# A change to a kernel

A Trainium2 kernel in raw Bass. Each change is traced through the code before it is run; then its result is given, and at the end why.

## The inputs

From the reference program:

~~~python
kernel_name = 'mk_adaln_attn_ffn_d1_seqx_r4_30e63d'
~~~

The reference program's inputs, by name, type and shape:

~~~text
x: float32 [64, 64, 256]
cond_8: float32 [64, 8]
L0_cond_W_base: float32 [256, 256]
L0_cond_b_base: float32 [256]
L0_cond_As: float32 [8, 16, 256]
L0_cond_Bs: float32 [8, 256, 16]
L0_attn_q_w: float32 [256, 256]
L0_attn_k_w: float32 [256, 256]
L0_attn_v_w: float32 [256, 256]
L0_attn_o_w: float32 [256, 256]
L0_attn_cs_w1: float32 [64, 256]
L0_attn_cs_b1: float32 [64]
L0_attn_cs_w2: float32 [16, 64]
L0_attn_cs_b2: float32 [16]
L0_attn_decay_params: float32 [16, 16]
L0_cond2_weight: float32 [8, 256, 256]
L0_cond2_mask: float32 [256, 256]
L0_cond2_bias: float32 [256]
L0_ffn_ln1_g: float32 [256]
L0_ffn_ln1_b: float32 [256]
L0_ffn_ln2_g: float32 [256]
L0_ffn_ln2_b: float32 [256]
L0_ffn_Wq: float32 [256, 256]
L0_ffn_Wk: float32 [256, 256]
L0_ffn_Wv: float32 [256, 256]
L0_ffn_Wo: float32 [256, 256]
L0_ffn_Wg: float32 [256, 8]
L0_ffn_W1: float32 [8, 256, 1024]
L0_ffn_b1: float32 [8, 1024]
L0_ffn_W2: float32 [8, 1024, 256]
L0_ffn_b2: float32 [8, 256]
~~~

## The kernel

This version passes the check below. Parts that the changes do not touch are left out, as marked.

~~~python
import concourse.bass as bass
from concourse import mybir
from contextlib import ExitStack
F32 = mybir.dt.float32
F16 = mybir.dt.float16
BF16 = mybir.dt.bfloat16
U32 = mybir.dt.uint32
I32 = mybir.dt.int32
ALU = mybir.AluOpType
ACT = mybir.ActivationFunctionType
AX_X = mybir.AxisListType.X
P = 128
B, T, D = 64, 64, 256
H, DH = 16, 16
E, R = 8, 16
F = 1024
CH = D // P
FC = F // P
GB = 4
GT = GB * T
NG = B // GB
NT = GT // P
# ... lines 23 to 34 stand in the diff
WE = 2 * D * F // P
W2_AT = WE // 2
W_SCALE = 256.0
DC = 64
# ... lines 39 to 43 left out
def bass_adaln_attn_ffn(nc, x_t, cond_t, w_base, b_base, lora_a, lora_b, wq, wk, wv, wo, cs_w1, cs_b1, cs_w2,
                        cs_b2, decay, c2_w, c2_mask, c2_bias, ln1_g, ln1_b, ln2_g, ln2_b, fq, fk, fv, fo, fg,
                        fw, fb1, fb2, ident_in, pad_ids, out):
    with ExitStack() as ctx:
        def sb(name, shape, dt=F32):
            return ctx.enter_context(nc.sbuf_tensor(name, shape, dt))
# ... lines 50 to 56 stand in the diff
        def carve(shape, dt=F32):
            n = 1
            for k in shape[1:]:
                n *= k
            words = n * (2 if dt in (F16, BF16) else 4) // 4
            a = arena[:, taken[0]:taken[0] + words]
            taken[0] += words
            assert taken[0] <= E * WE
            if dt != F32:
                a = a.bitcast(dt)
            names = "abcdefg"[:len(shape) - 1]
            if len(names) > 1:
                a = a.rearrange(f"p ({' '.join(names)}) -> p {' '.join(names)}", **dict(zip(names[1:], shape[2:])))
            return a
        xs = nc.dram_tensor("rows_by_expert", [NROWS, ROW // 2], I32, kind="Internal").ap()
        w_split = nc.dram_tensor("w_split", [P, E * 2, 2, W2_AT], F16, kind="Internal").ap()
        w_base_s = carve([P, CH, D])
# ... lines 74 to 84 stand in the diff
        cond_all = sb("cond_all", [P, E, B])
        b_base_s = sb("b_base_s", [P, CH])
        cs_b1_s = sb("cs_b1_s", [DC, 1])
        cs_b2_s = sb("cs_b2_s", [P, CH])
# ... lines 89 to 104 left out
        xt = carve([P, CH, GT])
        lora_h = carve([P, GT])
        y0t = carve([P, CH, GT])
        cs_h = carve([P, GT])
        lc = carve([P, CH * GT])
        lam = carve([P, CH * GT])
        lam_first = carve([P, CH * GT])
        cum = carve([P, CH * GT])
        cum_mid = carve([P, CH * GB])
        cum_inv = carve([P, CH * GT])
        v_decay = carve([P, GB, NR * CH, PW])
        k_decay = carve([P, CH, GB, 2, T])
# ... lines 117 to 124 stand in the diff
        q_block = carve([P, CH, GB, NR, T])
        q_pair = carve([P, CH, GB, 2, T], BF16)
# ... lines 127 to 135 stand in the diff
        mv = sb("mv", [P, NT, 2])
        var_e = sb("var_e", [P, NT])
        rstd = sb("rstd", [P, NT])
        row_max = sb("row_max", [P, GB, CH * NR])
# ... lines 140 to 143 left out
        top_i = sb("top_i", [P, NT, 8], U32)
        top_f = sb("top_f", [P, NT, 8])
        ex = sb("ex", [P, NT, E])
        ex_sum = sb("ex_sum", [P, NT])
        two_sum = sb("two_sum", [P, NT])
        pick = sb("pick", [P, NT, 2, E])
# ... lines 150 to 156 stand in the diff
        ones = sb("ones", [P, P])
        picked = sb("picked", [P, NT, E])
        rank = sb("rank", [P, NT, E])
        tot = sb("tot", [P, NT, E])
        before = sb("before", [P, NT + 1, E])
        region0 = sb("region0", [P, E])
        slot = sb("slot", [P, K, NT, E])
        pos_f = sb("pos_f", [P, K, NT])
# ... lines 165 to 179 stand in the diff
        past_n = sb("past_n", [P, NJT, E])
        tile_e = sb("tile_e", [P, NJT])
        tile_first = sb("tile_first", [P, NJT])
        tile_row = sb("tile_row", [P, NJT])
        tile_e_i = sb("tile_e_i", [P, NJT], I32)
        tile_row_i = sb("tile_row_i", [P, NJT], I32)
        ones8 = sb("ones8", [P, E])
        b1_all = sb("b1_all", [P, E, FC])
        b2_f = probs[0:1, :, :, :, :].rearrange("p b c r t -> p (b c r t)")[:, 0:E * D].rearrange("p (e d) -> p e d", e=E)
# ... lines 189 to 199 stand in the diff
                 "xg_made xg_used x1_ready x1_kept z_ready z_kept var_made rstd_made hn_made ht_ready ht_kept "
                 "qb_ready qb_kept kb_ready kb_kept vb_ready vb_kept smax_ready max_kept shift_made st_ready p_kept "
                 "pv_ready ctx_kept ctxt_ready ctxt_kept wo_ready z2_kept acc_made mt_ready mt_kept gate_ready lg_made "
                 "logits_kept ex_made stage_in split_made split_out m_made rows_made ranks_ready ranks_kept pos_made scattered acc_out "
                 "pads_out tables_made zero_rows t_ready xt_kept h_ready h_kept hid_split hi_made "
                 "ye_ready ye_kept added ").split()
        names += [f"srows_in{k}" for k in range(UNROLL)] + [f"w_in{e}" for e in range(E)]
        s = {n: sem(n) for n in names}
        CONSTS = 21
        DECAY_STEPS = 8
# ... lines 210 to 216 stand in the diff
            (w_base_s, w_base), (lora_a_s, lora_a), (lora_b_s, lora_b), (wq_s, wq), (wk_s, wk), (wv_s, wv),
            (wo_s, wo), (fq_s, fq), (fk_s, fk), (fv_s, fv), (fo_s, fo), (cs_w1_s, cs_w1), (cs_w2_s, cs_w2),
            (fg_s, fg), (c2_w_s, c2_w), (c2_mask_s, c2_mask), (cs_b1_s, cs_b1), (cs_b2_s, cs_b2),
            (decay_s, decay), (b_base_s, b_base), (ident, ident_in), (b1_all, fb1), (b2_f, fb2)]
        @block.sync
        def _(sp):
            for n in names:
                if n not in software:
                    sp.sem_inc(s[n], START)
            for dst, src in loads:
                sp.dma_start(dst[:], src).then_inc(s["weights_in"], 16)
            for j, src in enumerate((ln1_g, ln1_b)):
                sp.dma_start(lng[:, j, :], src).then_inc(s["weights_in"], 16)
            sp.dma_start(c2_bias_s[:], c2_bias.partition_broadcast(P)).then_inc(s["weights_in"], 16)
            sp.dma_start(cond_all[:], cond_t.partition_broadcast(P)).then_inc(s["weights_in"], 16)
            for e in range(E):
                sp.dma_start(cond_er[e * R:(e + 1) * R, :], cond_t[e, :].partition_broadcast(R)).then_inc(s["weights_in"], 16)
            for j in range(2):
                sp.dma_start(ln2_rows[:, j, :], (ln2_g, ln2_b)[j].partition_broadcast(P)).then_inc(s["weights_in"], 16)
            sp.wait_ge(s["consts_made"], START + CONSTS)
            sp.dma_start(out[NTOK:NTOK + P, :], zeros[:, :]).then_inc(s["zero_rows"], 16)
            sp.dma_start(pad_row[:, ID_AT:ID_AT + 2].bitcast(I32), pad_ids).then_inc(s["zero_rows"], 16)
            sp.dma_start(xt[:, :, :], x_t[:, :, 0:GT]).then_inc(s["xt_in"], 16)
            def weights_in(i):
                sp.wait_ge(s["split_made"], START + i)
                sp.dma_start(stage[:, :], fw[:, bass.ds(i, 1), :].rearrange("p e w -> p (e w)")).then_inc(s["stage_in"], 16)
            def halves_out(i):
                sp.wait_ge(s["split_made"], START + i + 1)
                sp.dma_start(w_split[:, bass.ds(i, 1), :, :].rearrange("p e s w -> p (e s) w"),
                             halves[:, :, :]).then_inc(s["split_out"], 16)
            def x_in(i):
                sp.wait_ge(s["x1t_kept"], START + i)
                sp.dma_start(xt[:, :, :], x_t[:, :, bass.ds(i * GT, GT)]).then_inc(s["xt_in"], 16)
            weights_in(0)
            x_in(1)
            with sp.Fori(2, NG) as i:
# ... lines 253 to 288 stand in the diff
            nc.gpsimd.memset(par_mask[:], 1.0).then_inc(s["consts_made"], 1)
            nc.gpsimd.memset(causal[:], 1.0).then_inc(s["consts_made"], 1)
            nc.gpsimd.memset(same_head[:], 1.0).then_inc(s["consts_made"], 1)
# ... lines 292 to 295 left out
            nc.gpsimd.memset(pad_row[:], 0.0).then_inc(s["consts_made"], 1)
            nc.gpsimd.memset(ones_h[:], 1.0).then_inc(s["consts_made"], 1)
# ... lines 298 to 306 left out
            pool.wait_ge(s["consts_made"], START + 18)
            nc.gpsimd.affine_select(out=lower[:, :], in_=lower[:, :], compare_op=ALU.is_gt, fill=0.0,
                                    base=0, pattern=[[1, P]], channel_multiplier=-1).then_inc(s["consts_made"], 1)
            pool.wait_ge(s["consts_made"], START + 19)
            for half in range(2):
                rows_ = slice(half * T, half * T + T)
                nc.gpsimd.affine_select(out=causal[rows_, :], in_=causal[rows_, :], compare_op=ALU.is_ge, fill=0.0,
                                        base=0, pattern=[[1, T]], channel_multiplier=-1).then_inc(s["consts_made"], 1)
                pool.wait_ge(s["consts_made"], START + 20 + half)
            pool.wait_ge(s["consts_made"], START + CONSTS)
            pool.wait_ge(s["mask_done"], START + 6)
            G = nc.gpsimd
            def then(ins, name, i, k):
                ins.then_inc(s[name], 1)
                pool.wait_ge(s[name], i * 2 + (START + k))
            def tick(n):
                pool.wait_ge(s["ticks"], START + n)
                G.tensor_tensor(pool_tick[:, 0:1], pool_tick[:, 1:2], pool_tick[:, 1:2], ALU.mult).then_inc(s["ticks"], 1)
            def first_norm(i):
                pool.wait_ge(s["var_made"], START + i * 2 + 1)
                G.tensor_tensor(rstd[:], var_e[:], expo[:], ALU.pow).then_inc(s["rstd_made"], 1)
            def scale_weights(i):
                pool.wait_ge(s["stage_in"], START + i * 16 + 16)
                then(G.tensor_tensor(stage[:, :], stage[:, :], scale_w[:, 0:1].to_broadcast([P, W2_AT]), ALU.mult), "split_steps", i, 1)
            def split_weights(i):
                pool.wait_ge(s["split_out"], START + i * 16)
                then(G.tensor_tensor(halves[:, 0, :], stage[:, :], scale_w[:, 1:2].to_broadcast([P, W2_AT]), ALU.add), "split_steps", i, 2)
                G.tensor_tensor(halves[:, 1, :], stage[:, :], halves[:, 0, :], ALU.subtract).then_inc(s["split_made"], 1)
            def shifts(i):
                for b in range(GB):
                    pool.wait_ge(s["max_kept"], START + i * GB + b + 1)
                    if b >= 2:
                        pool.wait_ge(s["st_ready"], START + i * GB + b - 1)
                    G.tensor_tensor(shift[:, b % 2, :, :], row_max[:, b, :].unsqueeze(2).to_broadcast([P, CH * NR, T]),
                                    diag_ones[:, :].unsqueeze(1).to_broadcast([P, CH * NR, T]), ALU.mult).then_inc(s["shift_made"], 1)
            def second_norm(i):
                pool.wait_ge(s["var_made"], START + i * 2 + 2)
                G.tensor_tensor(rstd[:], var_e[:], expo[:], ALU.pow).then_inc(s["rstd_made"], 1)
                pool.wait_ge(s["hn_made"], START + i * (2 * NT) + 2 * NT)
                then(G.tensor_tensor(m_tm[:, :, :], hn[:, :, :], ln2_rows[:, 0, :].unsqueeze(1).to_broadcast([P, NT, D]), ALU.mult), "row_steps", i, 1)
                G.tensor_tensor(m_tm[:, :, :], m_tm[:, :, :], ln2_rows[:, 1, :].unsqueeze(1).to_broadcast([P, NT, D]), ALU.add).then_inc(s["m_made"], 1)
            def expert_rows(i):
                pool.wait_ge(s["m_made"], START + i + 1)
                pool.wait_ge(s["scattered"], 16 + i * (K * NT * 16))
                then(G.tensor_tensor(rows[:, :, 0:D], m_tm[:, :, :], scale_w[:, 1:2].unsqueeze(2).to_broadcast([P, NT, D]), ALU.add), "row_steps", i, 2)
                G.tensor_tensor(rows[:, :, D:2 * D], m_tm[:, :, :], rows[:, :, 0:D], ALU.subtract).then_inc(s["rows_made"], 1)
            def scatter(i):
                pool.wait_ge(s["rows_made"], START + i + 1)
                pool.wait_ge(s["pos_made"], START + i + 1)
                tick(i)
                for t in range(NT):
                    for k in range(K):
                        G.indirect_dma_start(out=xs[:, :], out_offset=bass.IndirectOffsetOnAxis(ap=pos_u[:, k, t:t + 1], axis=0),
                                             in_=rows[:, t, :].bitcast(I32), in_offset=None).then_inc(s["scattered"], 16)
# ... lines 361 to 371 left out
            pool.wait_ge(s["zero_rows"], START + 32)
            pool.wait_ge(s["mask_done"], START + 6)
            G.indirect_dma_start(out=xs[:, :], out_offset=bass.IndirectOffsetOnAxis(ap=alone_pos[:, :], axis=0),
                                 in_=pad_row[:, :].bitcast(I32), in_offset=None).then_inc(s["scattered"], 16)
            G.indirect_dma_start(out=out[:, :], out_offset=bass.IndirectOffsetOnAxis(ap=pad_row[:, ID_AT:ID_AT + 2].bitcast(U32), axis=0),
                                 in_=zeros[:, :], in_offset=None, compute_op=ALU.add).then_inc(s["added"], 16)
            groups(0, finish=False, send=False)
            groups(1, send=False)
            with pool.Fori(2, NG) as h:
                groups(h)
            second_norm(NG - 1)
# ... lines 383 to 400 stand in the diff
                return nc.tensor.matmul(o, l, r, start=first, stop=last, skip_group_check=True)
            def wait(name, v):
                pe.wait_ge(s[name], START + v)
# ... lines 404 to 407 left out
            def project(o, w, x):
                for n in range(CH):
                    for c in range(CH):
                        last = mm(o[:, n * GT:(n + 1) * GT], w[:, c, n * P:(n + 1) * P], x[:, c, :], c == 0, c == CH - 1)
                return last
            def project_tokens(o, w, x):
                for t in range(NT):
                    for c in range(CH):
                        last = mm(o[:, t * D:(t + 1) * D], x[:, c, t * P:(t + 1) * P], w[:, c, :], c == 0, c == CH - 1)
                return last
            def to_features(o, x):
                for c in range(CH):
                    for t in range(NT):
                        last = nc.tensor.transpose(o[:, c * GT + t * P:c * GT + (t + 1) * P], x[:, t, c * P:(c + 1) * P], ident[:, :])
                return last
            def lora(i):
                wait("xt_in", i * 16 + 16)
                wait("s_kept", i * GB)
                for c in range(CH):
                    last = mm(bank[0][:, 0:GT], lora_a_s[:, c, :], xt[:, c, :], c == 0, c == CH - 1)
# ... lines 428 to 438 left out
            def decay_first(i):
                wait("y0_kept", i + 1)
                wait("x1t_kept", i)
# ... lines 442 to 477 left out
            def x1_to_tokens(i):
                wait("x1t_kept", i + 1)
# ... lines 480 to 483 left out
                last.then_inc(s["x1_ready"], 1)
            def mixed(i, g):
# ... lines 486 to 492 left out
                last.then_inc(s["z_ready"] if g == E - 1 else s["xg_used"], 1)
            def first_norm(i):
                wait("x1_kept", i + 1)
                wait("hn_made", i * (2 * NT) + NT)
                to_features(bank[5], hn).then_inc(s["ht_ready"], 1)
            def softmax_operands(i):
                wait("ht_kept", i + 1)
                wait("logits_kept", i)
                project(bank[6], fq_s, ht).then_inc(s["qb_ready"], 1)
                wait("ctxt_kept", i)
                project(bank[7], fk_s, ht).then_inc(s["kb_ready"], 1)
                wait("z_kept", i + 1)
                project_tokens(bank[4], fv_s, ht).then_inc(s["vb_ready"], 1)
# ... lines 506 to 539 left out
            def context_to_features(i):
                wait("p_kept", i * GB + GB)
                wait("ctx_kept", i * NT + NT)
                to_features(bank[7], ctxn).then_inc(s["ctxt_ready"], 1)
            def context_projection(i):
                wait("ctxt_kept", i + 1)
                project_tokens(bank[4], fo_s, ctx_t).then_inc(s["wo_ready"], 1)
# ... lines 547 to 549 left out
            def gating(i):
# ... lines 551 to 554 left out
                last.then_inc(s["gate_ready"], 1)
            def ranks(i):
                wait("lg_made", i + 1)
                pk = picked[:, :, :].rearrange("p t e -> p (t e)")
                mm(bank[3][:, 0:NT * E], lower[:, :], pk, True, True)
                mm(bank[3][:, NT * E:2 * NT * E], ones[:, :], pk, True, True).then_inc(s["ranks_ready"], 1)
# ... lines 561 to 625 left out
            wait("ranks_kept", NG)
            wait("mt_kept", NG)
            wait("tables_made", 3)
# ... lines 629 to 680 stand in the diff
                act.wait_ge(s[name], START + v)
            A = nc.scalar.activation
            wait("weights_in", W_IN)
            A(base_t[:, :], decay_s[:, :], ACT.Tanh, scale=0.5).then_inc(s["derived"], 1)
# ... lines 685 to 692 left out
            def keep_y0(i):
                wait("y0_ready", i + 1)
                wait("q_ready", i)
                for o in range(CH):
                    last = A(y0t[:, o, :], bank[1][:, o * GT:(o + 1) * GT], ACT.Identity, bias=b_base_s[:, o:o + 1])
                last.then_inc(s["y0_kept"], 1)
            def keep_decay_first(i):
                wait("cs1_ready", i + 1)
                A(cs_h[0:DC, :], bank[2][0:DC, 0:GT], ACT.Tanh, bias=cs_b1_s[:, :]).then_inc(s["cs1_kept"], 1)
            def keep_decay_second(i):
                wait("cs2_ready", i + 1)
                wait("k_kept", i)
                for c in range(CH):
                    last = A(lc[:, c * GT:(c + 1) * GT], bank[0][:, c * GT:(c + 1) * GT], ACT.Tanh, scale=0.5, bias=half_b2[:, c:c + 1])
# ... lines 707 to 711 left out
            def keep_y(i):
                wait("y_ready", i + 1)
                wait("o_ready", i)
                nc.scalar.copy(yt[:, :, :], bank[1][:, :].rearrange("p (c t) -> p c t", c=CH)).then_inc(s["y_kept"], 1)
            def keep_x1(i):
                wait("acc_out", i * 16)
                wait("x1_ready", i + 1)
                nc.scalar.copy(acc[:, :, :], bank[5][:, :].rearrange("p (t d) -> p t d", t=NT)).then_inc(s["x1_kept"], 1)
            def keep_norm(i):
                wait("ht_ready", i + 1)
                wait("gate_ready", i)
                for c in range(CH):
                    last = A(ht[:, c, :], bank[5][:, c * GT:(c + 1) * GT], ACT.Identity, scale=lng[:, 0, c:c + 1], bias=lng[:, 1, c:c + 1])
                last.then_inc(s["ht_kept"], 1)
# ... lines 726 to 735 left out
            def keep_softmax_values(i):
                wait("vb_ready", i + 1)
                wait("pv_ready", i * NT)
                keep_values(bank[4], v_pair).then_inc(s["vb_kept"], 1)
            def exponentials(i, b):
                wait("st_ready", i * GB + b + 1)
                A(probs[:, b, :, :, :].rearrange("p c r t -> p (c r t)"), bank[7 if b % 2 == 0 else 4][:, :], ACT.Exp,
                  scale=float(DH) ** -0.5).then_inc(s["p_kept"], 1)
# ... lines 744 to 749 left out
            def router(i):
                wait("lg_made", i + 1)
                A(ex[:, :, :], lg[:, :, :], ACT.Exp).then_inc(s["ex_made"], 1)
            def put_out(i):
                wait("acc_made", i + 1)
                act.dma_start(out[bass.ds(i * GT, GT), :].rearrange("(n p) d -> p n d", p=P), acc[:, :, :]).then_inc(s["acc_out"], 16)
            def groups(i, finish=True, begin=True):
# ... lines 757 to 769 left out
                if begin:
                    keep_y(i)
# ... lines 772 to 780 left out
            keep_y(0)
# ... lines 782 to 787 left out
            put_out(NG - 1)
            wait("tables_made", 3)
            wait("split_made", NG)
# ... lines 791 to 804 stand in the diff
                hidden(i, False)
        @block.vector
        def _(dve):
            V = nc.vector
            steps = {"setup_steps": 0, "decay_steps": 0, "ffn_steps": 0, "route_steps": 0, "table_steps": 0}
            def wait(name, v):
                dve.wait_ge(s[name], (16 if name in software else START) + v)
            def then(ins, name, base=0):
                steps[name] += 1
                ins.then_inc(s[name], 1)
                dve.wait_ge(s[name], base + (START + steps[name]))
            def step(ins):
                then(ins, "setup_steps")
            def tick():
                V.tensor_copy(tick_s[:, 0:1], tick_s[:, 1:2])
# ... lines 820 to 822 left out
            V.memset(region0[:, :], 0.0)
# ... lines 824 to 826 left out
            V.memset(scale_w[:, 0:1], W_SCALE)
            V.memset(scale_w[:, 1:2], 0.0)
            V.tensor_copy(pid[:, :], pid_u[:, :])
            V.tensor_copy(id_h[:, :], ident[:, :])
# ... lines 831 to 837 stand in the diff
            step(V.tensor_scalar(b2_f[:, :, :], b2_f[:, :, :], W_SCALE, None, ALU.mult))
            step(V.tensor_copy(b2_s[:, 0, :, :], b2_f[:, :, :]))
            step(V.tensor_tensor(b2_s[:, 1, :, :], b2_f[:, :, :], b2_s[:, 0, :, :], ALU.subtract))
            for half in range(2):
                rows_ = slice(half * T, half * T + T)
                V.memset(same_head[rows_, 1 - half, :], 0.0)
                V.memset(v_pair[rows_, :, :, PV + half:PV + half + 1], 1.0)
                V.tensor_copy(diag_ones[rows_, :], ident[rows_, rows_]).then_inc(s["mask_done"], 1)
            V.tensor_reduce(par_mask[:, 0:1], ident[:, :].rearrange("p (q a f) -> p q a f", a=2, f=DH)[:, :, 0, :], mybir.AxisListType.XY, ALU.add).then_inc(s["mask_done"], 1)
            V.tensor_reduce(par_mask[:, 1:2], ident[:, :].rearrange("p (q a f) -> p q a f", a=2, f=DH)[:, :, 1, :], mybir.AxisListType.XY, ALU.add).then_inc(s["mask_done"], 1)
            V.tensor_scalar(half_b2[:], cs_b2_s[:], 0.5, None, ALU.mult).then_inc(s["mask_done"], 1)
            step(V.tensor_tensor(c2_w_s[:, :, :, :], c2_w_s[:, :, :, :],
                                 c2_mask_s[:, :, :].unsqueeze(2).to_broadcast([P, CH, E, D]), ALU.mult))
            wait("derived", 1)
            step(V.tensor_scalar(base_t[:, :], base_t[:, :], 0.5, 0.5, ALU.mult, ALU.add))
            V.tensor_scalar(base_11[:, :], base_t[:, :], 1.1, None, ALU.mult)
            V.tensor_scalar(base_01[:, :], base_t[:, :], 0.1, None, ALU.mult).then_inc(s["mask_done"], 1)
            wait("mask_done", 6)
            def keep_lora(i):
                wait("lora_ready", i + 1)
                wait("y0_ready", i)
                V.scalar_tensor_tensor(out=lora_h[:, :].rearrange("p (b t) -> p b t", t=T), in0=bank[0][:, 0:GT].rearrange("p (b t) -> p b t", t=T),
                                       scalar=LORA_SCALE, in1=cond_er[:, bass.ds(i * GB, GB)].unsqueeze(2).to_broadcast([P, GB, T]),
                                       op0=ALU.mult, op1=ALU.mult).then_inc(s["lora_kept"], 1)
            def decays(i):
# ... lines 863 to 876 left out
                first = cum[:, :].rearrange("p (n t) -> p n t", t=T)[:, :, 0:HALF]
# ... lines 878 to 896 left out
            def keep_scores(i, b):
                wait("s_ready", i * GB + b + 1)
                wait("y_ready", i)
                V.tensor_tensor(s_decay[:, b, :, :, :].rearrange("p c r t -> p (c r) t"),
                                bank[3 * (b % 2)][:, :].rearrange("p (n t) -> p n t", t=T),
                                causal[:, :].unsqueeze(1).to_broadcast([P, CH * NR, T]), ALU.mult).then_inc(s["s_kept"], 1)
            def keep_x1t(i):
                wait("o_ready", i + 1)
                wait("xg_made", i * E)
                wait("x1_ready", i)
                V.tensor_tensor(x1t[:, :, :], bank[2][:, :].rearrange("p (c t) -> p c t", c=CH), xt[:, :, :], ALU.add).then_inc(s["x1t_kept"], 1)
            def mix_operand(i, g):
                if g == 0:
                    wait("x1t_kept", i + 1)
                if g >= 2:
                    wait("xg_used", i * (E - 1) + g - 1)
                else:
                    wait("z_ready", i)
                V.tensor_tensor(xg[:, g % 2, :, :].rearrange("p c (b t) -> p c b t", t=T),
                                x1t[:, :, :].rearrange("p c (b t) -> p c b t", t=T),
                                cond_all[:, g, bass.ds(i * GB, GB)].unsqueeze(1).unsqueeze(3).to_broadcast([P, CH, GB, T]), ALU.mult).then_inc(s["xg_made"], 1)
            def ffn_step(ins, i):
                then(ins, "ffn_steps", i * FFN_STEPS)
            def norm(i, k):
# ... lines 921 to 927 left out
                V.tensor_scalar(var_e[:, :], mv[:, :, 1], EPS, None, ALU.add).then_inc(s["var_made"], 1)
            def normalise(i, k):
                wait("rstd_made", i * 2 + k + 1)
                wait("ht_ready", i + k)
                for t in range(NT):
                    V.tensor_scalar(hn[:, t, :], z[:, t, :], mv[:, t, 0:1], rstd[:, t:t + 1], ALU.subtract, ALU.mult).then_inc(s["hn_made"], 1)
            def keep_z(i):
                steps["ffn_steps"] = 0
                wait("z_ready", i + 1)
                V.tensor_tensor(z[:, :, :], bank[4][:, :].rearrange("p (t d) -> p t d", t=NT),
                                c2_bias_s[:, :].unsqueeze(1).to_broadcast([P, NT, D]), ALU.add).then_inc(s["z_kept"], 1)
# ... lines 939 to 958 left out
            def keep_weighted(i, t):
# ... lines 960 to 963 left out
                V.tensor_tensor(ctxn[:, t, :].rearrange("p (h a f) -> p h a f", a=2, f=DH),
                                pv[:, :, 0:PV].rearrange("p h (a f) -> p h a f", a=2),
                                sum_inv[:, t, :, :].unsqueeze(3).to_broadcast([P, CH * NR, 2, DH]), ALU.mult).then_inc(s["ctx_kept"], 1)
            def keep_z2(i):
                wait("wo_ready", i + 1)
                V.tensor_tensor(z[:, :, :], bank[4][:, :].rearrange("p (t d) -> p t d", t=NT), z[:, :, :], ALU.add).then_inc(s["z2_kept"], 1)
                wait("z2_kept", i + 1)
                norm(i, 1)
            def finish_z2(i):
                normalise(i, 1)
                wait("x1_kept", i + 1)
                V.tensor_tensor(acc[:, :, :], acc[:, :, :], z[:, :, :], ALU.add).then_inc(s["acc_made"], 1)
            def keep_logits(i):
                wait("gate_ready", i + 1)
                V.tensor_copy(lg[:, :, :], bank[6][:, 0:NT * E].rearrange("p (t e) -> p t e", e=E)).then_inc(s["logits_kept"], 1)
            def route(i):
# ... lines 980 to 997 left out
                V.tensor_tensor(picked[:, :, :], pick[:, :, 0, :], pick[:, :, 1, :], ALU.add).then_inc(s["lg_made"], 1)
                wait("lg_made", i + 1)
            def rank_rows(i):
# ... lines 1001 to 1009 left out
                wait("scattered", i * (K * NT * 16))
# ... lines 1011 to 1086 left out
            finish_z2(NG - 1)
            keep_logits(NG - 1)
            route(NG - 1)
            rank_rows(NG - 1)
# ... lines 1091 to 1101 stand in the diff
            link(V.tensor_tensor(past[:, :, :], tiles_to[:, :].unsqueeze(1).to_broadcast(bc_e),
                                 tile_j[:, :].unsqueeze(2).to_broadcast(bc_e), ALU.is_le))
            link(V.tensor_tensor(past_n[:, :, :], past[:, :, :], n_tiles[:, :].unsqueeze(1).to_broadcast(bc_e), ALU.mult))
# ... lines 1105 to 1111 stand in the diff
            link(V.tensor_scalar(tile_e[:, :], tile_e[:, :], float(E - 1), None, ALU.min))
# ... lines 1113 to 1151 stand in the diff
            keep_y(NI - 1, UNROLL - 1, expert(NI - 1, UNROLL - 1), False)
def kernel(x, cond_8, L0_cond_W_base, L0_cond_b_base, L0_cond_As, L0_cond_Bs, L0_attn_q_w, L0_attn_k_w, L0_attn_v_w,
           L0_attn_o_w, L0_attn_cs_w1, L0_attn_cs_b1, L0_attn_cs_w2, L0_attn_cs_b2, L0_attn_decay_params,
# ... lines 1155 to 1164 left out
    arrays = {
# ... lines 1166 to 1174 left out
        "cs_w2": np.repeat(t(L0_attn_cs_w2), DH, axis=1),
# ... lines 1176 to 1200 left out
~~~

## The check

Each version is built for the chip and then run in the instruction-level simulator with its race detector on. The run must end, and the outputs must be finite and agree with the reference within bounds. A version can fail by a data race, a semaphore race, a deadlock, NaN or inf, wrong values, a read of memory that it has not written, or a refusal by the build. The simulator fills memory that was never written with NaN and refuses most reads of bytes that still belong to an earlier tile. The race detector takes semaphore waits and drains, with what follows from them, as order. Queue order serves between TensorE's matmuls and transposes, except in the row-tile case below; on another engine it does not order a compute instruction's write after an earlier compute instruction's read, whatever the distance. It also counts as data races, when nothing orders them, two engines on one PSUM bank and 32-partition quadrant, reads included; two matmuls from different row tiles of one tiling mode into one bank and quadrant; and two Pool instructions in which different Q7 cores both read or both write the same 16 partitions, the cores being counted from each operand's start partition. A wait on an engine's compute instruction covers its earlier compute instructions. Most reads of SBUF or PSUM bytes last written under another tensor's name are refused, padding included.

## Change 1, to the kernel above

~~~diff
--- before.py
+++ after.py
@@ -23,12 +23,16 @@
 NR = 4
 NTOK = B * T
 K = 2
-REGION = NTOK + P
-NROWS = E * REGION + P
-NJ = NTOK * K // P + E
+ST = 2
+TB = ST * P
+REGION = NTOK + TB
+NROWS = E * REGION + TB
+NJ = NTOK * K // TB + E
 UNROLL = 4
 NI = NJ // UNROLL
 NJT = NJ + UNROLL
+NK = NTOK // TB + 1
+HC = 4
 G_AT = 2 * D
 ID_AT = G_AT + 2 * E
 ROW = ID_AT + 2
@@ -50,7 +54,7 @@
         def sem(name):
             return ctx.enter_context(nc.semaphore(name))
         bank = [ctx.enter_context(nc.psum_tensor(f"bank{i}", [P, 512], F32)) for i in range(8)]
-        tbank = [b[:, 0:2 * CH * P // 2].bitcast(F16) for b in bank[6:8]]
+        tbank = [b[:, :].bitcast(F16).rearrange("p (q t) -> p q t", t=TB) for b in bank[6:8]]
         w_all = sb("w_all", [P, E, 2, 2, W2_AT], F16)
         arena = w_all[:, :, :, :, :].rearrange("p e k s w -> p (e k s w)").bitcast(F32)
         taken = [0]
@@ -74,11 +78,9 @@
         lora_a_s = carve([P, CH, P])
         lora_b_s = carve([P, D])
         wq_s, wk_s, wv_s, wo_s = [carve([P, CH, D]) for n in ("wq_s", "wk_s", "wv_s", "wo_s")]
-        fq_s, fk_s, fv_s, fo_s = [carve([P, CH, D]) for n in ("fq_s", "fk_s", "fv_s", "fo_s")]
         cs_w1_s = sb("cs_w1_s", [P, CH, DC])
         cs_w2_s = sb("cs_w2_s", [DC, D])
         fg_s = sb("fg_s", [P, CH, E])
-        c2_w_s = carve([P, CH, E, D])
         c2_mask_s = sb("c2_mask_s", [P, CH, D])
         c2_bias_s = sb("c2_bias_s", [P, D])
         cond_er = sb("cond_er", [P, B])
@@ -117,8 +119,10 @@
         q_decay = carve([P, CH, GB, NR, T])
         s_decay = carve([P, GB, CH, NR, T])
         yt = carve([P, CH, GT])
+        c2_w_s = carve([P, CH, E, D])
+        xg = carve([P, 2, CH, GT])
         x1t = carve([P, CH, GT])
-        xg = carve([P, 2, CH, GT])
+        fq_s, fk_s, fv_s, fo_s = [carve([P, CH, D]) for n in ("fq_s", "fk_s", "fv_s", "fo_s")]
         ht = carve([P, CH, GT])
         v_pair = carve([P, GB, NR * CH, PW])
         k_pair = carve([P, CH, GB, 2, T])
@@ -127,9 +131,9 @@
         k_block = carve([P, CH, GB, NR, T], BF16)
         probs = carve([P, GB, CH, NR, T])
         ctx_t = carve([P, CH, GT])
-        hn = sb("hn", [P, NT, D])
-        z = sb("z", [P, NT, D])
-        ctxn = sb("ctxn", [P, NT, D])
+        hn = carve([P, NT, D])
+        z = carve([P, NT, D])
+        ctxn = carve([P, NT, D])
         tick_s = sb("tick_s", [P, 2])
         pool_tick = sb("pool_tick", [P, 2])
         stats = sb("stats", [P, NT, 6])
@@ -150,7 +154,8 @@
         m_tm = sb("m_tm", [P, NT, D])
         acc = sb("acc", [P, NT, D])
         stage = sb("stage", [P, W2_AT])
-        halves = sb("halves", [P, 2, W2_AT], F16)
+        hid_s = sb("hid_s", [P, 2, 2, FC, TB], F16)
+        halves = hid_s[:, 0, :, :, :].rearrange("p s f t -> p s (f t)")
         rows = sb("rows", [P, NT, ROW], F16)
         ln2_rows = sb("ln2_rows", [P, 2, D])
         lower = sb("lower", [P, P])
@@ -165,15 +170,15 @@
         pos_u = sb("pos_u", [P, K, NT], U32)
         tok_g = sb("tok_g", [P, NT])
         pad_row = sb("pad_row", [P, ROW], F16)
-        pad_pos = sb("pad_pos", [P, E], U32)
+        pad_at = sb("pad_at", [P, E], I32)
         alone_pos = sb("alone_pos", [P, 1], U32)
-        pad_pos_f = sb("pad_pos_f", [P, E])
+        pad_at_f = sb("pad_at_f", [P, E])
         pid_u = sb("pid_u", [P, 1], I32)
         pid = sb("pid", [P, 1])
-        tile_k = sb("tile_k", [P, NTOK // P + 1])
+        tile_k = sb("tile_k", [P, NK])
         tile_ku = sb("tile_ku", [P, NJT], I32)
         tile_j = sb("tile_j", [P, NJT])
-        cmp_k = sb("cmp_k", [P, E, NTOK // P + 1])
+        cmp_k = sb("cmp_k", [P, E, NK])
         n_tiles = sb("n_tiles", [P, E])
         tiles_to = sb("tiles_to", [P, E])
         past = sb("past", [P, NJT, E])
@@ -189,11 +194,10 @@
         b2_s = sb("b2_s", [1, 2, E, D], F16)
         ones_h = sb("ones_h", [1, P], F16)
         id_h = sb("id_h", [P, P], F16)
-        srows = sb("srows", [P, UNROLL, ROW], F16)
-        sxt = sb("sxt", [P, 2, 2 * CH, P], F16)
-        hid = stage[:, :].rearrange("p (k f t) -> p k f t", k=2, f=FC)
-        hid_s = halves[:, :, :].rearrange("p s w -> p (s w)").rearrange("p (k s f t) -> p k s f t", k=2, s=2, f=FC)
-        ys = sb("ys", [P, 2, D])
+        srows = sb("srows", [P, UNROLL, ST, ROW], F16)
+        sxt = sb("sxt", [P, 2, 2 * CH, TB], F16)
+        hid = stage[:, :].rearrange("p (f t) -> p f t", f=FC)
+        ys = sb("ys", [P, ST, D])
         names = ("weights_in xt_in consts_made mask_done derived setup_steps decay_steps ffn_steps route_steps table_steps row_steps split_steps ticks "
                  "lora_ready lora_kept y0_ready y0_kept cs1_ready cs1_kept cs2_ready lc_kept v_ready v_kept "
                  "k_ready k_kept q_ready q_kept s_ready s_kept y_ready y_kept o_ready x1t_kept "
@@ -210,7 +214,7 @@
         FFN_STEPS = 6
         ROUTE_STEPS = 18
         START = 1
-        software = ("scattered", "added", "pads_out")
+        software = ("scattered", "added")
         HALF = T // 2
         block = ctx.enter_context(nc.Block())
         loads = [
@@ -253,36 +257,53 @@
                 x_in(i)
                 halves_out(i - 2)
                 weights_in(i - 1)
+            def expert_in(e):
+                sp.dma_start(w_all[:, e, :, :, :], w_split[:, 2 * e:2 * e + 2, :, :]).then_inc(s[f"w_in{e}"], 16)
             halves_out(NG - 2)
             weights_in(NG - 1)
+            sp.wait_ge(s["split_out"], START + (NG - 1) * 16)
+            sp.wait_ge(s["x1t_kept"], START + NG)
+            sp.wait_ge(s["stage_in"], START + NG * 16)
+            for e in range(3):
+                expert_in(e)
+            sp.wait_ge(s["z_ready"], START + NG)
+            expert_in(3)
+            sp.wait_ge(s["x1_ready"], START + NG)
+            sp.wait_ge(s["ht_kept"], START + NG)
+            sp.wait_ge(s["vb_ready"], START + NG)
+            expert_in(4)
             halves_out(NG - 1)
             sp.wait_ge(s["split_out"], START + NG * 16)
-            sp.wait_ge(s["acc_out"], START + NG * 16)
+            sp.wait_ge(s["gate_ready"], START + NG)
+            for e in range(5, E):
+                expert_in(e)
+            sp.wait_ge(s["zero_rows"], START + 32)
             sp.wait_ge(s["scattered"], 16 + NG * K * NT * 16)
-            sp.wait_ge(s["lg_made"], START + NG)
-            sp.wait_ge(s["gate_ready"], START + NG)
-            sp.wait_ge(s["rows_made"], START + NG)
-            sp.wait_ge(s["zero_rows"], START + 32)
-            sp.wait_ge(s["xt_in"], START + NG * 16)
+            sp.wait_ge(s["tables_made"], START + 1)
+            pads = pad_row[:, :].bitcast(I32)
             for e in range(E):
-                sp.dma_start(w_all[:, e, :, :, :], w_split[:, 2 * e:2 * e + 2, :, :]).then_inc(s[f"w_in{e}"], 16)
-                if e == 0:
-                    sp.wait_ge(s["pads_out"], E * 16)
-                    sp.wait_ge(s["tables_made"], START + 2)
+                at = sp.value_load(pad_at[0:1, e:e + 1], min_val=0, max_val=E * REGION)
+                for n in range(ST):
+                    sp.dma_start(xs[bass.ds(at + n * P, P), :], pads).then_inc(s["pads_out"], 16)
+            sp.dma_start(xs[E * REGION + P:NROWS, :], pads).then_inc(s["pads_out"], 16)
+            sp.wait_ge(s["pads_out"], START + (E * ST + 1) * 16)
+            sp.wait_ge(s["tables_made"], START + 3)
             def load(i, k):
                 j = i * UNROLL + k
                 row = sp.value_load(tile_row_i[0:1, bass.ds(j, 1)], min_val=0, max_val=E * REGION)
-                sp.dma_start(srows[:, k, :].bitcast(I32), xs[bass.ds(row, P), :]).then_inc(s[f"srows_in{k}"], 16)
+                sp.dma_start(srows[:, k, :, :].bitcast(I32),
+                             xs[bass.ds(row, TB), :].rearrange("(n p) w -> p n w", p=P)).then_inc(s[f"srows_in{k}"], 16)
             for k in range(UNROLL):
                 load(0, k)
             with sp.Fori(1, NI) as i:
                 for k in range(UNROLL):
-                    sp.wait_ge(s["added"], 16 + (i * UNROLL + (k - UNROLL + 1)) * 16)
+                    sp.wait_ge(s["added"], 16 + (i * UNROLL + (k - UNROLL + 1)) * (ST * 16))
                     load(i, k)
-            sp.wait_ge(s["added"], 16 + (NJ - UNROLL + 1) * 16)
+            sp.wait_ge(s["added"], 16 + (NJ - UNROLL + 1) * (ST * 16))
             load(NI, 0)
-            sp.wait_ge(s["added"], 16 + NJ * 16)
+            sp.wait_ge(s["added"], 16 + NJ * ST * 16)
             sp.wait_ge(s["srows_in0"], START + (NI + 1) * 16)
+            sp.wait_ge(s["acc_out"], START + NG * 16)
         W_IN = 16 * (len(loads) + 2 + 2 + E + 2)
         @block.gpsimd
         def _(pool):
@@ -383,18 +404,16 @@
             scatter(NG - 2)
             expert_rows(NG - 1)
             scatter(NG - 1)
-            pool.wait_ge(s["tables_made"], START + 1)
-            for e in range(E):
-                G.indirect_dma_start(out=xs[:, :], out_offset=bass.IndirectOffsetOnAxis(ap=pad_pos[:, e:e + 1], axis=0),
-                                     in_=pad_row[:, :].bitcast(I32), in_offset=None).then_inc(s["pads_out"], 16)
             with pool.Fori(0, NI) as i:
                 for k in range(UNROLL):
-                    j = i * UNROLL + k
-                    pool.wait_ge(s["added"], 16 + j * 16)
-                    pool.wait_ge(s["ye_kept"], START + j + 1)
-                    tick(NG + j)
-                    G.indirect_dma_start(out=out[:, :], out_offset=bass.IndirectOffsetOnAxis(ap=srows[:, k, ID_AT:ID_AT + 2].bitcast(U32), axis=0),
-                                         in_=ys[:, k % 2, :], in_offset=None, compute_op=ALU.add).then_inc(s["added"], 16)
+                    for st in range(ST):
+                        j = i * (UNROLL * ST) + (k * ST + st)
+                        pool.wait_ge(s["added"], 16 + j * 16)
+                        pool.wait_ge(s["ye_kept"], START + j + 1)
+                        tick(NG + j)
+                        G.indirect_dma_start(out=out[:, :],
+                                             out_offset=bass.IndirectOffsetOnAxis(ap=srows[:, k, st, ID_AT:ID_AT + 2].bitcast(U32), axis=0),
+                                             in_=ys[:, st, :], in_offset=None, compute_op=ALU.add).then_inc(s["added"], 16)
         @block.tensor
         def _(pe):
             def mm(o, l, r, first, last):
@@ -629,52 +648,54 @@
             def transposes(i, k):
                 wait(f"srows_in{k % UNROLL}", (i + k // UNROLL) * 16 + 16)
                 for q in range(2 * CH):
-                    last = nc.tensor.transpose(tbank[k % 2][:, q * P:(q + 1) * P], srows[:, k % UNROLL, q * P:(q + 1) * P], id_h[:, :])
+                    for st in range(ST):
+                        last = nc.tensor.transpose(tbank[k % 2][:, q, st * P:(st + 1) * P],
+                                                   srows[:, k % UNROLL, st, q * P:(q + 1) * P], id_h[:, :])
                 last.then_inc(s["t_ready"], 1)
             def up(i, k, e, first):
                 j = i * UNROLL + k
                 x = sxt[:, k % 2, :, :]
                 wait("xt_kept", j + 1)
-                for hf in range(2):
-                    if not (first and k < 2):
-                        wait("h_kept", i * (2 * UNROLL) + (2 * k + hf - 3))
-                    for f in range(4):
-                        o = bank[2 * (k % 2) + hf][:, f * P:(f + 1) * P]
-                        at = (hf * 4 + f) * P
-                        n = 0
+                for n in range(HC):
+                    if not (first and k == 0):
+                        wait("h_kept", j * HC + (n + 1 - HC))
+                    for f in range(2 * n, 2 * n + 2):
+                        o = bank[n][:, (f % 2) * TB:(f % 2 + 1) * TB]
                         for c in range(CH):
                             for ws, xsi in ((0, 0), (0, 1), (1, 0)):
-                                w = w_all[:, bass.ds(e, 1), 0, ws, c * F + at:c * F + at + P].rearrange("p o w -> p (o w)")
-                                last = mm(o, w, x[:, xsi * CH + c, :], n == 0, n == 5)
-                                n += 1
+                                w = w_all[:, bass.ds(e, 1), 0, ws, c * F + f * P:c * F + (f + 1) * P].rearrange("p o w -> p (o w)")
+                                last = mm(o, w, x[:, xsi * CH + c, :], c == 0 and ws == 0 and xsi == 0, c == CH - 1 and ws == 1)
                     last.then_inc(s["h_ready"], 1)
-            def down(i, k, e):
+            def down(i, k, e, first):
                 j = i * UNROLL + k
-                wait("hid_split", j * 2 + 2)
-                o = bank[4 + k % 2][:, 0:D]
-                for sp_ in range(2):
-                    mm(o, ones_h[:, :], b2_s[:, sp_, bass.ds(e, 1), :].rearrange("p o w -> p (o w)"), sp_ == 0, False)
-                for f in range(FC):
-                    for ws, hs in ((0, 0), (0, 1), (1, 0)):
-                        w = w_all[:, bass.ds(e, 1), 1, ws, f * D:(f + 1) * D].rearrange("p o w -> p (o w)")
-                        last = mm(o, hid_s[:, k % 2, hs, f, :], w, False, f == FC - 1)
-                last.then_inc(s["ye_ready"], 1)
+                if not first:
+                    wait("ye_kept", j * ST)
+                wait("hid_split", j * HC + HC)
+                for st in range(ST):
+                    o = bank[4 + st][:, 0:D]
+                    for half in range(2):
+                        mm(o, ones_h[:, :], b2_s[:, half, bass.ds(e, 1), :].rearrange("p o w -> p (o w)"), half == 0, False)
+                    for f in range(FC):
+                        for ws, hs in ((0, 0), (0, 1), (1, 0)):
+                            w = w_all[:, bass.ds(e, 1), 1, ws, f * D:(f + 1) * D].rearrange("p o w -> p (o w)")
+                            last = mm(o, hid_s[:, k % 2, hs, f, st * P:(st + 1) * P], w, False, f == FC - 1 and ws == 1)
+                    last.then_inc(s["ye_ready"], 1)
             def expert(i, k):
-                j = i * UNROLL + k
-                return pe.value_load(tile_e_i[0:1, bass.ds(j, 1)], min_val=0, max_val=E - 1)
+                return pe.value_load(tile_e_i[0:1, bass.ds(i * UNROLL + k, 1)], min_val=0, max_val=E - 1)
             def body(i, first):
+                e = {k: expert(i, k) for k in range(0 if first else -1, UNROLL)}
                 for k in range(UNROLL):
-                    up(i, k, expert(i, k), first)
+                    up(i, k, e[k], first)
                     transposes(i, k + 1)
                     if not (first and k == 0):
-                        down(i, k - 1, expert(i, k - 1))
+                        down(i, k - 1, e[k - 1], first and k == 1)
             for e in range(E):
                 wait(f"w_in{e}", 16)
             transposes(0, 0)
             body(0, True)
             with pe.Fori(1, NI) as i:
                 body(i, False)
-            down(NI - 1, UNROLL - 1, expert(NI - 1, UNROLL - 1))
+            down(NI - 1, UNROLL - 1, expert(NI - 1, UNROLL - 1), False)
         @block.scalar
         def _(act):
             def wait(name, v):
@@ -791,14 +812,15 @@
             wait("split_out", NG * 16)
             def hidden(i, first):
                 for k in range(UNROLL):
-                    e = act.value_load(tile_e_i[0:1, bass.ds(i * UNROLL + k, 1)], min_val=0, max_val=E - 1)
-                    for hf in range(2):
-                        wait("h_ready", i * (2 * UNROLL) + 2 * k + hf + 1)
-                        if not (first and k < 2):
-                            wait("hid_split", i * (2 * UNROLL) + (2 * k + hf - 3))
-                        for f in range(4):
-                            last = A(hid[:, k % 2, hf * 4 + f, :], bank[2 * (k % 2) + hf][:, f * P:(f + 1) * P], ACT.Gelu_apprx_tanh,
-                                     scale=1.0 / W_SCALE, bias=b1_all[:, bass.ds(e, 1), hf * 4 + f])
+                    j = i * UNROLL + k
+                    e = act.value_load(tile_e_i[0:1, bass.ds(j, 1)], min_val=0, max_val=E - 1)
+                    for n in range(HC):
+                        wait("h_ready", j * HC + (n + 1))
+                        if not (first and k == 0):
+                            wait("hid_split", j * HC + (n + 1 - HC))
+                        for f in range(2 * n, 2 * n + 2):
+                            last = A(hid[:, f, :], bank[n][:, (f % 2) * TB:(f % 2 + 1) * TB], ACT.Gelu_apprx_tanh,
+                                     scale=1.0 / W_SCALE, bias=b1_all[:, bass.ds(e, 1), f])
                         last.then_inc(s["h_kept"], 1)
             hidden(0, True)
             with act.Fori(1, NI) as i:
@@ -831,7 +853,7 @@
             V.tensor_copy(tile_j[:, :], tile_ku[:, :])
             step(V.tensor_copy(iota8[:, :], iota8u[:, :]))
             V.tensor_scalar(alone_pos[:, :], pid[:, :], float(E * REGION), None, ALU.add)
-            V.tensor_scalar(tile_k[:, :], tile_j[:, 0:NTOK // P + 1], float(P), None, ALU.mult)
+            V.tensor_scalar(tile_k[:, :], tile_j[:, 0:NK], float(TB), None, ALU.mult)
             step(V.tensor_scalar(region0[:, :], iota8[:, :], float(REGION), None, ALU.mult))
             step(V.tensor_scalar(tok_g[:, :], tile_j[:, 0:NT], float(P), None, ALU.mult))
             step(V.tensor_scalar(tok_g[:, :], tok_g[:, :], pid[:, 0:1], None, ALU.add))
@@ -1091,11 +1113,10 @@
             def link(ins):
                 then(ins, "table_steps")
             count = before[:, 0, :]
-            link(V.tensor_tensor(pad_pos_f[:, :], count, region0[:, :], ALU.add))
-            link(V.tensor_scalar(pad_pos_f[:, :], pad_pos_f[:, :], pid[:, 0:1], None, ALU.add))
-            V.tensor_copy(pad_pos[:, :], pad_pos_f[:, :]).then_inc(s["tables_made"], 1)
-            link(V.tensor_tensor(cmp_k[:, :, :], count.unsqueeze(2).to_broadcast([P, E, NTOK // P + 1]),
-                                 tile_k[:, :].unsqueeze(1).to_broadcast([P, E, NTOK // P + 1]), ALU.is_gt))
+            link(V.tensor_tensor(pad_at_f[:, :], count, region0[:, :], ALU.add))
+            V.tensor_copy(pad_at[:, :], pad_at_f[:, :]).then_inc(s["tables_made"], 1)
+            link(V.tensor_tensor(cmp_k[:, :, :], count.unsqueeze(2).to_broadcast([P, E, NK]),
+                                 tile_k[:, :].unsqueeze(1).to_broadcast([P, E, NK]), ALU.is_gt))
             link(V.tensor_reduce(n_tiles[:, :], cmp_k[:, :, :], AX_X, ALU.add))
             link(V.tensor_tensor_scan(tiles_to[:, :], ones8[:, :], n_tiles[:, :], 0.0, ALU.mult, ALU.add))
             bc_e = [P, NJT, E]
@@ -1105,7 +1126,7 @@
             V.tensor_reduce(tile_e[:, :], past[:, :, :], AX_X, ALU.add)
             link(V.tensor_reduce(tile_first[:, :], past_n[:, :, :], AX_X, ALU.add))
             link(V.tensor_tensor(tile_row[:, :], tile_j[:, :], tile_first[:, :], ALU.subtract))
-            link(V.tensor_scalar(tile_row[:, :], tile_row[:, :], float(P), None, ALU.mult))
+            link(V.tensor_scalar(tile_row[:, :], tile_row[:, :], float(TB), None, ALU.mult))
             link(V.scalar_tensor_tensor(out=tile_row[:, :], in0=tile_e[:, :], scalar=float(REGION), in1=tile_row[:, :],
                                         op0=ALU.mult, op1=ALU.add))
             link(V.tensor_scalar(tile_row[:, :], tile_row[:, :], float(E * REGION), None, ALU.min))
@@ -1113,39 +1134,40 @@
             V.tensor_copy(tile_row_i[:, :], tile_row[:, :]).then_inc(s["tables_made"], 1)
             V.tensor_copy(tile_e_i[:, :], tile_e[:, :]).then_inc(s["tables_made"], 1)
             wait("tables_made", 3)
-            def keep_xt(i, k):
+            def keep_xt(i, k, first):
                 j = i * UNROLL + k
                 wait("t_ready", j + 1)
-                if not (isinstance(i, int) and j < 2):
-                    wait("h_ready", 2 * j - 2)
-                V.tensor_copy(sxt[:, k % 2, :, :], tbank[k % 2][:, :].rearrange("p (q t) -> p q t", t=P)).then_inc(s["xt_kept"], 1)
-            def split_hidden(i, k, hf, first):
+                if not (first and k < 2):
+                    wait("h_ready", j * HC - HC)
+                V.tensor_copy(sxt[:, k % 2, :, :], tbank[k % 2][:, :, :]).then_inc(s["xt_kept"], 1)
+            def split_hidden(i, k, n, first):
                 j = i * UNROLL + k
-                fs = slice(hf * 4, hf * 4 + 4)
-                wait("h_kept", 2 * j + hf + 1)
+                fs = slice(2 * n, 2 * n + 2)
+                wait("h_kept", j * HC + (n + 1))
                 if not (first and k < 2):
-                    wait("ye_ready", j - 1)
-                V.tensor_copy(hid_s[:, k % 2, 0, fs, :], hid[:, k % 2, fs, :]).then_inc(s["hi_made"], 1)
-                wait("hi_made", 2 * j + hf + 1)
-                V.tensor_tensor(hid_s[:, k % 2, 1, fs, :], hid[:, k % 2, fs, :], hid_s[:, k % 2, 0, fs, :], ALU.subtract).then_inc(s["hid_split"], 1)
+                    wait("ye_ready", j * ST - ST)
+                V.tensor_copy(hid_s[:, k % 2, 0, fs, :], hid[:, fs, :]).then_inc(s["hi_made"], 1)
+                wait("hi_made", j * HC + (n + 1))
+                V.tensor_tensor(hid_s[:, k % 2, 1, fs, :], hid[:, fs, :], hid_s[:, k % 2, 0, fs, :], ALU.subtract).then_inc(s["hid_split"], 1)
             def keep_y(i, k, e, first):
-                j = i * UNROLL + k
-                wait("ye_ready", j + 1)
-                if not (first and k < 2):
-                    wait("added", (j - 1) * 16)
-                gate = srows[:, k % UNROLL, G_AT:ID_AT].bitcast(F32)[:, bass.ds(e, 1)]
-                V.tensor_scalar(ys[:, k % 2, :], bank[4 + k % 2][:, 0:D], gate, 1.0 / W_SCALE, ALU.mult, ALU.mult).then_inc(s["ye_kept"], 1)
+                for st in range(ST):
+                    j = i * (UNROLL * ST) + (k * ST + st)
+                    wait("ye_ready", j + 1)
+                    if not first:
+                        wait("added", (j + 1 - ST) * 16)
+                    gate = srows[:, k % UNROLL, st, G_AT:ID_AT].bitcast(F32)[:, bass.ds(e, 1)]
+                    V.tensor_scalar(ys[:, st, :], bank[4 + st][:, 0:D], gate, 1.0 / W_SCALE, ALU.mult, ALU.mult).then_inc(s["ye_kept"], 1)
             def expert(i, k):
                 return dve.value_load(tile_e_i[0:1, bass.ds(i * UNROLL + k, 1)], min_val=0, max_val=E - 1)
             def body(i, first):
                 for k in range(UNROLL):
-                    split_hidden(i, k, 0, first)
-                    keep_xt(i, k + 1)
-                    split_hidden(i, k, 1, first)
+                    for n in range(HC):
+                        split_hidden(i, k, n, first)
+                    keep_xt(i, k + 1, first)
                     if not (first and k == 0):
-                        keep_y(i, k - 1, expert(i, k - 1), first)
+                        keep_y(i, k - 1, expert(i, k - 1), first and k == 1)
             wait("split_out", NG * 16)
-            keep_xt(0, 0)
+            keep_xt(0, 0, True)
             body(0, True)
             with dve.Fori(1, NI) as i:
                 body(i, False)
~~~

### Trace

1. Hunks in order.
- Constants: TB=256, REGION=4096+256=4352, NROWS=8·4352+256=35072, NJ=32+8=40, NI=10, NJT=44, NK=17, HC=4.
- `tbank`: the whole of banks 6 and 7 as F16.
- Arena: `c2_w_s`, `xg` and `fq_s..fo_s` move; `hn`, `z`, `ctxn` become carved.
- `hid_s` doubles and `halves` is its slot 0; `pad_at` is I32; the `tile_k` and `cmp_k` sizes change.
- `srows`, `sxt`, `hid`, `ys` are reshaped; `pads_out` leaves `software`.
- SP: expert weight loads are issued early, pads become plain DMAs, and the `acc_out` wait moves to the end.
- Pool: the pad scatter goes and the add loop runs per half tile.
- PE, ACT, DVE: 256-row tiles with four hidden chunks; the tables use TB.

2. Shapes. `tbank` holds 4·256 F16 = 2048 B, one bank. `up` writes 2·256 fp32 = 512 columns, one bank. `halves` is `hid_s[:,0]`: 2·8·256 = [2, 2048], as its users need. `hid` is 8·256 = 2048 words, the size of `stage`. `tile_j[:, 0:NK]` takes 17 of 44 columns. Load NI,0 reads tile 40 of 44; its row is clamped to E·REGION=34816, and 34816+256=35072=NROWS. These fit.

3. Space. `hid_s` adds 8192 B, `srows` 4240 B, `sxt` 2048 B; `hn`, `z`, `ctxn` give back 6144 B and the tables over 2500 B. Net growth is near 5.5 KB. Several tensors are unseen, so the total cannot be formed.

4. Arena offsets in words, taking no carve in the unseen lines 89-104 and PW near 34: wo ends at 3072, xt..cum_inv at 7176, v_decay 8264, k_decay 9288, q_decay 11336, s_decay 13384, yt 13896, c2_w_s 17992, xg 19016, x1t 19528, fq..fo 21576, ht 22088, probs 29832, ctx_t 30344, hn 30856, z 31368, ctxn 31880. The limit is 32768. An expert takes 4096 words.

5. Experts 0 to 2 cover words 0-12287. Does `x1t_kept >= START+NG` retire all of it? That add follows `o_ready`, whose matmuls follow the last readers of s_decay and v_decay on TensorE and are themselves the last readers of wo, and DVE's xt read is the add itself. Expert 3 (12288-16383) adds yt and part of `c2_w_s`, retired by `z_ready`. Expert 4 (16384-20479) holds the rest of `c2_w_s`, xg, x1t, fq and part of fk, retired by `z_ready`, `x1_ready` and `vb_ready`. `w_split` entries 0-9 are complete, since `split_out` is at 15·16 with only fifteen DMAs issued. These hold.

6. Can SP stall by placing `halves_out(NG - 1)` after `z_ready` and `vb_ready`? Nothing in the last group's z or vb chain waits for `split_out` at NG·16; only the tail does. No cycle is seen there.

7. Experts 5 to 7 wait for `split_out` NG·16 and `gate_ready` NG. Expert 7 covers 28672-32767, so it overwrites `hn`, `z` and `ctxn`. Pool reads `hn` in `second_norm`; the only form carrying the second norm's gains is `m_tm`, so the gate probably follows `m_made`, though those lines are left out. `z` differs: `finish_z2` does `normalise(i, 1)`, then `V.tensor_tensor(acc[:, :, :], acc[:, :, :], z[:, :, :], ALU.add).then_inc(s["acc_made"], 1)`. The printed route to the gate starts at `hn_made`, before that add. The printed waiter on `acc_made` is `put_out`. ACT's `put_out(NG - 1)` stands just before `wait("tables_made", 3)`, so the evacuations feeding the gate precede it on ACT. No printed line orders DVE's read of `z` before SP's DMA into expert 7. An unseen wait on `acc_made` in `gating` could close this one.

8. The removed wait needs its own trace. Before, SP waited `acc_out` at NG·16 before loading any expert, so every add into `out` came after every `put_out`. Now that wait is SP's last line. Which line orders Pool's first `compute_op=ALU.add` into `out` after the last `put_out`?
- Pool waits `added`, `ye_kept` and its own tick; none comes from `acc_out`.
- `ye_kept` comes from DVE, which waits `ye_ready` and `added`.
- PE waits `ranks_kept`, `mt_kept`, `tables_made`, `w_in{e}`, `srows_in`, `h_kept`, `hid_split`, `xt_kept` and `ye_kept`.
- ACT issues `put_out(NG - 1)`, then waits `tables_made`, `split_made`, `split_out` and goes on. Issuing the DMA is not its completion.
- SP's pads wait `zero_rows`, `scattered` and `tables_made`.
- `keep_x1(i)` waits `acc_out` at i·16, so at i=15 it covers groups 0-14 only.
So group 15's write of `out[3840:4096, :]` has no completion wait ahead of the adds.

9. Do the bytes overlap? The add goes by token ids in `srows`, and each of tokens 3840-4095 is routed to two experts. The indirect add's destination is `out[:, :]`. The Trainium skill's DMA page says an accumulate reads its destination and writes it later with nothing holding the bytes, and that another DMA's write beside it needs a completion semaphore. Group 15's tokens are therefore written by ACT's DMA and accumulated by Pool's, unordered. Elapsed time between them is no order for the detector.

10. The remaining pipeline, j=0, 1, 5, 39. `up` for j=5 waits `h_kept` 17..20, the chunks of j=4. `keep_xt` waits `h_ready` 4(j-1), so `up(j-2)` has finished with that `sxt` slot. `split_hidden` waits `ye_ready` 2(j-1), so `down(j-2)` is done with the `hid_s` slot. `down` waits `ye_kept` 2j for banks 4 and 5. `keep_y` waits `added` for the same half of tile j-1, freeing its `ys` half. At j=39 the final `keep_y` and SP's wait for 80 adds match. No cycle appears.

11. Pads. `pads_out` now starts at START and SP waits for START+17·16, matching 8·2+1 DMAs. Each expert's pads span count..count+255, at most 4352 rows, inside its region. Rows 34816+128.. do not meet the alone rows. These agree.

12. Weighing. Step 8 stands on printed lines and holds on every schedule: the last `put_out` into `out` and Pool's accumulating DMAs have nothing between them. Step 7, `z` under expert 7's load, comes earlier in the run but partly rests on unseen lines. Both are data races, and no build or deadlock fault was found ahead of them. The forecast is that the race detector reports a data race.

Verdict before the run: it fails with a data race (chance of passing: 7 in 100).

### Result

The version failed with a data race.

~~~text
RaceCondition: Single-core race (core 0)
WRITE(w_all) without proper synchronization with prior op READ(w_all) which is DVE instruction #1504, but this WRITE is only synchronized with DVE instructions through #1503. The current op is SDMA packets on HWDGE queue of SP (qSPDynamicHW) engines 0,1,2,3,4,5,6,7,8,9,10,11,12,13,14,15 (#94 on engine 0).
Prior Instruction I-6921 : DVE TensorTensor wait:S[x1_kept]>=17 out=[dt.float32@acc_set:[[512, 128], [1, 512]]] in=[dt.float32@acc_set:[[512, 128], [1, 512]], dt.float32@w_all_set+30856:[[32768, 128], [1, 512]]] op=AluOpType.add  update:S[acc_made]++1
Current Instruction I-250 :  SP DMACopy out=[dt.float16@w_all_set+57344:[[65536, 128], [1, 8192]]] in=[dt.float16@w_split_set+57344:[[65536, 128], [1, 8192]]] queue=qSPDynamicHW mode=Copy oob_is_err=True cce_op=AluOpType.bypass single_packet=False ant_dge_precooked=True  update:S[w_in7]+=16
~~~

## Trying a fix

Step 7 found this: I-6921, the `acc_made` add, reads `z` at word 30856, while I-250 fills expert 7 from F16 offset 57344, word 28672. `w_in7` must wait for `acc_made` NG. Step 8's missing `acc_out` order before Pool's accumulating adds is mended too.

~~~diff
--- before.py
+++ after.py
@@ -276,6 +276,8 @@
             sp.wait_ge(s["split_out"], START + NG * 16)
             sp.wait_ge(s["gate_ready"], START + NG)
-            for e in range(5, E):
+            for e in range(5, E - 1):
                 expert_in(e)
+            sp.wait_ge(s["acc_made"], START + NG)
+            expert_in(E - 1)
             sp.wait_ge(s["zero_rows"], START + 32)
             sp.wait_ge(s["scattered"], 16 + NG * K * NT * 16)
@@ -405,4 +407,5 @@
             expert_rows(NG - 1)
             scatter(NG - 1)
+            pool.wait_ge(s["acc_out"], START + NG * 16)
             with pool.Fori(0, NI) as i:
                 for k in range(UNROLL):
~~~

The new SP wait retires DVE's last read of `z`, and DVE reaches that add without any expert weight. The Pool wait completes all sixteen `put_out` DMAs before the first tail add; they need nothing from the tail, so no cycle arises. Both counts are the final ones. The risk is another fault hidden behind the first: Pool's read of `hn` is likely covered through the gate, and the SBUF total has already passed the build. Chance of passing: 83 in 100.

The patched version passed the check.

The run confirms that the reported pair is gone and that no later fault stops the check; the patched version was not run on a chip. The patch cures the fault. It gives up overlap of expert 7's load with the last `z` add, and of Pool's tail adds with the last `put_out`; experts 5 and 6 stay early. The `acc_out` hunk was never run alone. That the gate covers Pool's `hn` read is guessed at left-out lines.

## Why change 1 failed

The rule comes from the Trainium skill's architecture page: engines synchronise only through semaphores, and unsynchronised access to one memory is a real hazard. A chip could feed the add half-loaded weights, so it is exposed too. Before the change `z` was its own `sb` tensor, and SP's early `acc_out` wait at NG·16, which follows `acc_made` through `put_out`, stood before each expert load.

The trace in hindsight. The reported pair is the one in step 7, which was left open on the unseen `gating` lines; the result settles that they supplied no order after `acc_made`. Step 8 decided the forecast with another race, on `out`. The printed lines support it: `keep_x1(15)` covers only groups 0-14. No run reported it, and the patched version adds a wait for it. That no left-out line waits for the last `put_out` is not shown, so this second race is likely rather than proved. Step 8's sentence that before the change every add into `out` came after every `put_out` is too wide: Pool's first accumulating DMA, which adds `zeros` into `out` before the groups start, waited for no `acc_out`. The sentence holds for the tail's adds.

Step 3 is false: "Net growth is near 5.5 KB". The tables give back 512 + 2048 + 64 + 896 = 3520 B, so net growth is 14480 − 6144 − 3520 = 4816 B.

Step 4's start for `z`, 30856, is confirmed. Step 7's "probably follows `m_made`" for `hn` rested on left-out lines.

To carry over. When a buffer moves into a region that later loads overwrite and a late completion wait is moved away, list the last reader of every carved buffer and every access that the old wait ordered, then find what orders each one before the new access, such as a wait, direct or through other engines, or an explicit drain, that covers that access. For a compute instruction, a wait on it or on a later compute instruction of its engine serves; for a DMA, its full completion count.
